# A change to a kernel

A Trainium2 kernel in raw Bass. Each change is traced through the code before it is run; then its result is given, and at the end why.

## The inputs

From the reference program:

~~~python
kernel_name = 'mk_vit_tower_d1_tok_img256_r4_ccaee5'
~~~

The reference program's inputs, by name, type and shape:

~~~text
x: float32 [4, 64, 56, 56]
L0_tok_w1: float32 [192, 64]
L0_tok_b1: float32 [192]
L0_tok_w2: float32 [64, 64]
L0_tok_b2: float32 [64]
L0_tok_pos_emb: float32 [7, 7]
L0_attn_Wq: float32 [64, 64]
L0_attn_Wk: float32 [64, 64]
L0_attn_Wv: float32 [64, 64]
L0_ffn_Wr: float32 [64, 8]
L0_ffn_br: float32 [8]
L0_ffn_W1: float32 [8, 64, 128]
L0_ffn_b1: float32 [8, 128]
L0_ffn_W2: float32 [8, 128, 64]
L0_ffn_b2: float32 [8, 64]
L0_ffn_gamma: float32 [64]
L0_ffn_beta: float32 [64]
~~~

## The kernel

This version passes the check below. Parts that the changes do not touch are left out, as marked.

~~~python
import math
import numpy as np
import concourse.bass as bass
from concourse import mybir
from contextlib import ExitStack
F32 = mybir.dt.float32
F16 = mybir.dt.float16
BF16 = mybir.dt.bfloat16
I32 = mybir.dt.int32
LOW = F16
ALU = mybir.AluOpType
ACT = mybir.ActivationFunctionType
AX = mybir.AxisListType
B, C, HT = 4, 64, 56
WS, NH = 4, 8
WT = WS * WS
NTOK = HT * HT
NW = HT // WS
NPAIR = NW * NW // 2
TILES = -(-NTOK // 128)
UT = 5
UPB = TILES // UT
UNITS = B * UPB
# ... lines 24 to 27 left out
HFL = (NTOK - (UPB - 1) * UTOK) // 2
# ... lines 29 to 73 left out
def vit_tower(nc, x, wts, Wq, Wk, Wv, Wr, br, experts, gamma, beta, cst, out, tok):
    ctx = ExitStack()
    with ctx:
# ... lines 77 to 81 left out
        bank = [two[:, 512 * (i - 3):512 * (i - 3) + 512] if i in (3, 4) else ctx.enter_context(nc.psum_tensor(f"bank{i}", [128, 512], F32)) for i in range(8)]
# ... lines 83 to 105 left out
        def cut(n, dt=F32):
# ... lines 107 to 126 left out
        ln_q = sb("ln_q", [128, UT * C])
# ... lines 128 to 143 left out
        yo = [cut(UT * C).rearrange("p (t c) -> p t c", c=C) for _ in range(2)]
        y2 = [cut(UT * C) for _ in range(2)]
        w2f = ln_q[:, 0:C]
# ... lines 147 to 153 left out
        ln_s3 = [ln_s, cut(6 * UT)]
        ln_c3 = [ln_c[:, :], cut(UT * C)]
# ... lines 156 to 165 left out
        gar, ber = (sb(n, [128, C]) for n in ("gar", "ber"))
        ones = sb("ones", [128, 128])
        S = {n: sem(n) for n in (
# ... lines 169 to 207 left out
            "root_ready",
            "tokens_normed",
            "tokens_transposed",
            "tokens_t_copied",
            "window_phase_done",
            "last_values_moved",
            "glob_weights_centred",
            "glob_products_ready",
            "product_max_ready",
            "product_part_ready",
            "job_computed",
            "job_used",
            "query_high",
            "maxima_ready",
            "energies_ready",
            "exp_ready",
            "step_added",
            "sums_copied",
            "expert_input_ready",
            "expert_input_transposed",
            "expert_input_t_copied",
            "router_step_vector",
            "router_step_tensor",
            "logits_shifted",
            "router_exp_ready",
            "gelu_loaded",
            "second_weights_ready",
            "hidden_sums_ready",
            "hidden_ready",
            "expert_sums_ready",
            "expert_sums_copied",
            "expert_out_ready",
            "expert_out_read",
# ... lines 241 to 246 stand in the diff
        )}
        block = ctx.enter_context(nc.Block())
        class Chain:
            def __init__(self, eng, name):
                self.eng, self.sem, self.n = eng, S[name], 0
            def __call__(self, ins, lag=0, meanwhile=None):
                self.n += 1
                ins.then_inc(self.sem, 1)
                if meanwhile:
                    meanwhile()
                if self.n > lag:
                    self.eng.wait_ge(self.sem, self.n - lag)
            def mark(self, ins):
                self.n += 1
                ins.then_inc(self.sem, 1)
                return self.n
            def done(self, n):
                self.eng.wait_ge(self.sem, n)
        def halves(ap):
            return ap.rearrange("p (n q) -> p n q", q=WT)
        def bc(ap, shape):
            return ap.to_broadcast(shape)
        def tk(ap, c=C):
            return ap.rearrange("p (t c) -> p t c", c=c)
        def half(i):
            return HFL if i % UPB == UPB - 1 else HF
        def unit_tiles(u):
            return slice(u * UT, u * UT + UT)
        PAIRS = UT * NKC
        LEAD = 5
        UNIT_ORDER = ("XXEEEEEVVFMMMVVEVEEVXEEVM"
                      "MMVVVEEEEEVVMMEQEVVMMMVVE"
                      "VMEVEEEVTEEVMMMEVVVXXVV")
# ... lines 280 to 372 left out
                        act, end = start + 410, start + 530
                        exp_end[i, n] = end + HANDOVER_NS
                    elif kind == "M":
                        dve, end = start + 603, start + 685
                    elif kind == "L":
                        dve, end = start + 943, start + 484
                    elif kind == "Q":
                        act = max(act, done + 100) + 360
                        start = max(dve, act + 140)
                        dve, end = start + 400, start + 480
                    elif kind == "T":
                        dve, end = start + 412, start + 483
                        shifted[i] = end + HANDOVER_NS
                    else:
                        dve, end = start + (500, 1110)[part], start + (500, 580)[part]
                    free[k] = end + HANDOVER_NS
            return choice
        bank_of = bank_order()
        job_of, njobs = {}, 0
        for kind, i, n in global_work:
            for part in range(0 if kind == "E" else WRITES[kind]):
                job_of[kind, i, n, part] = njobs
                njobs += 1
        STAGES = 8
        def unit_of(it, stage):
            u = it - stage
            return u if 0 <= u < UNITS else None
        def bands_needed(u):
            b, s_ = u // UPB, u % UPB
            return NW * b + min(NW, -(-UP * (s_ + 1) // (NW // 2)))
        def band_rows(u):
            s_ = u % UPB
            return list(range(8 * UT * s_ // NW, min(NW, 8 * UT * (s_ + 1) // NW)))
# ... lines 406 to 411 stand in the diff
        def _(sp):
            def load_x(b):
                head = HEAD_ROWS if b == 0 else 0
                image = []
                for hf in range(2):
                    off = 4 * (1 - hf)
                    image.append(raw[b % 2][64 * hf:64 * hf + 64, off:off + HT * RW].rearrange("p (r c) -> p r c", c=RW))
                    if head:
                        sp.dma_start(image[hf][:, 0:head, 0:HT], x[b, :, 2:2 + head, :]).then_inc(S["image_head_loaded"], 16)
                for hf, im in enumerate(image):
                    sp.dma_start(im[:, head:HT - 2, 0:HT], x[b, :, 2 + head:HT, :]).then_inc(S[f"image_loaded{b % 2}"], 16)
                    sp.dma_start(im[:, HT - 2:HT, 0:HT], x[b, :, 0:2, :]).then_inc(S[f"image_loaded{b % 2}"], 16)
            sp.dma_start(wt[:, :], wts).then_inc(S["win_weights_loaded"], 16)
            load_x(0)
            load_x(1)
            for d, s in ((wq2, Wq), (wk2, Wk), (wv2, Wv)):
                for hf in range(2):
                    sp.dma_start(d[:, 64 * hf:64 * hf + 64], s).then_inc(S["glob_weights_loaded"], 16)
            sp.dma_start(wr[:, :], Wr).then_inc(S["glob_weights_loaded"], 16)
            sp.dma_start(brr[:, :], br.to_broadcast([B, NE])).then_inc(S["glob_weights_loaded"], 16)
            sp.dma_start(gar[:, :], gamma.to_broadcast([128, C])).then_inc(S["glob_weights_loaded"], 16)
            sp.dma_start(ber[:, :], beta.to_broadcast([128, C])).then_inc(S["glob_weights_loaded"], 16)
            for b in range(2, B):
                sp.wait_ge(S["band_ordered"], NW * (b - 1))
                load_x(b)
            for b in range(B):
                sp.wait_ge(S["tokens_normed"], (b + 1) * UPB)
                sp.wait_ge(S["last_values_moved"], 16 * b + 1)
                sp.dma_start(xvd[64:128, b, :], xv[0:64, (b + 1) * TILES - 1, :]).then_inc(S["last_values_moved"], 16)
            sp.wait_ge(S["window_phase_done"], 1)
            sp.wait_ge(S["expert_chosen"], 2)
            for b in range(B):
                for k in range(2):
# ... lines 445 to 461 stand in the diff
        @block.gpsimd
        def _(g):
            ch = Chain(g, "gpsimd_chain")
            for b in range(B):
                ch(g.memset(xw[:, b * UPB * UC + NPAIR * WT:(b + 1) * UPB * UC], 0.0))
            ch(g.memset(ones[:, :], 1.0))
            g.memset(xvd[:, :, :], 0.0).then_inc(S["last_values_moved"], 1)
            ch(g.memset(nhalf[:, :], -0.5))
            ch(g.memset(valid[:, :], 1.0))
            ch(g.memset(valid[64:128, UT - 1:UT], 0.0))
            ch(g.memset(xv[:, :, 63:64], 1.0))
            ch(g.memset(xv.rearrange("p (b t) c -> p b t c", b=B)[64:128, :, TILES - 1, 63:64], 0.0))
            g.wait_ge(S["consts_loaded"], 16)
            g.tensor_copy(id16[:, :], ident).then_inc(S["setup_done"], 1)
            g.wait_ge(S["setup_done"], 1)
            def wrap(b, r0=0, r1=HT):
                if r1 < HT:
                    g.wait_ge(S["image_head_loaded"], 32)
                else:
                    g.wait_ge(S[f"image_loaded{b % 2}"], 64 * (b // 2 + 1))
                rows = raw[b % 2][64:128, 0:HT * RW].rearrange("p (r c) -> p r c", c=RW)
                ch(g.tensor_copy(rows[:, r0:r1, HT:HT + 2], rows[:, r0:r1, 0:2]))
            def order(b, wi):
                band = raw[b % 2][:, 6 + wi * WS * RW:6 + (wi + 1) * WS * RW].rearrange("p (i c) -> p i c", c=RW)
                src = band[:, :, 0:56].rearrange("p i (m q) -> p m i q", q=8)[:, :, :, 0:4]
                at0 = b * UPB * UC + wi * (NW // 2) * WT
                dst = xw[:, at0:at0 + (NW // 2) * WT].rearrange("p (m i q) -> p m i q", i=WS, q=WS)
                g.tensor_copy(dst, src).then_inc(S["band_ordered"], 1)
                g.wait_ge(S["band_ordered"], NW * b + wi + 1)
            def s_shift(u):
                g.wait_ge(S["scores_max_ready"], 2 * u + 2)
                s = s1.rearrange("p (n k) -> p n k", k=WT)
                g.tensor_tensor(s, s, bc(mx.rearrange("p (n o) -> p n o", o=1), [128, UT * NH, WT]), ALU.subtract).then_inc(S["scores_shifted"], 1)
                g.wait_ge(S["scores_shifted"], u + 1)
            def scale_tokens(u):
                y = ln_s[:, 4 * UT:5 * UT]
                g.wait_ge(S["root_ready"], u + 1)
                if u % UPB == UPB - 1:
                    ch(g.tensor_tensor(y, y, valid[:, :], ALU.mult))
                xvu = xv[:, unit_tiles(u), 0:63]
                g.tensor_tensor(xvu, tk(ln_c[:, :])[:, :, 0:63], bc(y.rearrange("p (t o) -> p t o", o=1), [128, UT, 63]), ALU.mult).then_inc(S["tokens_scaled"], 1)
                if u >= 1:
                    g.wait_ge(S["tokens_transposed"], u)
                if u % UPB == UPB - 1:
                    ch(g.tensor_copy(xnu[:, :, 63:128:64], bc(valid[:, :].rearrange("p (t o) -> p t o", o=1), [128, UT, 2])))
                elif u % UPB == 0 and u:
# ... lines 508 to 513 left out
            def root(n, stats):
                var, y = (stats[:, k * UT:(k + 1) * UT] for k in (3, 4))
                g.wait_ge(S["variance_ready"], n + 1)
                g.tensor_tensor(y, var, nhalf[:, :], ALU.pow).then_inc(S["root_ready"], 1)
            wrap(0, 0, HEAD_ROWS)
            for wi in range(NW):
# ... lines 520 to 522 left out
                if wi == 5:
                    g.wait_ge(S["win_weights_loaded"], NW1)
                    g.tensor_tensor(bias[:, :, :], cs[:, C_EDGE:C_EDGE + TILES * WT].rearrange("p (t k) -> p t k", k=WT),
                                    bc(posq.rearrange("p (o k) -> p o k", o=1), [128, TILES, WT]), ALU.add).then_inc(S["setup_done"], 1)
                    g.wait_ge(S["setup_done"], 2)
            for it in range(UNITS + STAGES):
                u = unit_of(it, 1)
                if u is not None:
                    b, s_ = u // UPB + 1, u % UPB
                    if b < B:
                        if s_ == 0:
                            wrap(b)
                        for wi in range(3 * s_, min(NW, 3 * s_ + 3)):
                            order(b, wi)
                u = unit_of(it, 2)
                if u is not None:
                    s_shift(u)
                u = unit_of(it, 5)
                if u is not None:
                    root(u, ln_s[:, :])
                    scale_tokens(u)
            def add_beta(i):
                g.wait_ge(S["expert_input_ready"], i + 1)
                hu = h[:, unit_tiles(i), :]
                ch(g.tensor_tensor(hu, hu, bc(ber[:, :].rearrange("p (o c) -> p o c", o=1), [128, UT, C]), ALU.add))
            g.wait_ge(S["glob_weights_loaded"], NW2)
            for i in range(UNITS - 2):
                root(UNITS + i, ln_s[:, :])
                add_beta(i)
            root(2 * UNITS - 2, ln_s[:, :])
            add_beta(UNITS - 2)
            root(2 * UNITS - 1, ln_s[:, :])
            add_beta(UNITS - 1)
            def out_rest(u):
                g.wait_ge(S["out_normed"], u + 1)
                y3 = tk(y2[u % 2])
                ch(g.tensor_tensor(y3, y3, bc(gar[:, :].rearrange("p (o c) -> p o c", o=1), [128, UT, C]), ALU.mult))
                if u >= 2:
# ... lines 561 to 570 stand in the diff
            a.dma_start(cs[:, :], cst).then_inc(S["consts_loaded"], 16)
            a.wait_ge(S["win_weights_loaded"], NW1)
            a.wait_ge(S["consts_loaded"], 16)
            ch(a.activation(bqs[:, :], bqc, ACT.Copy, scale=float(1 / math.sqrt(C / NH))))
            def out_t_copy(u):
                a.wait_ge(S["win_out_transposed"], u + 1)
                if u >= 1:
                    a.wait_ge(S["projection_ready"], u)
                a.activation(ots, bank[7][:, 0:384], ACT.Copy).then_inc(S["win_out_t_copied"], 1)
            def place_queries(u):
                a.wait_ge(S["queries_projected"], u + 1)
                if u >= 2:
                    a.wait_ge(S["win_scores_ready"], u - 1)
                for hf in range(2):
                    r = slice(64 * hf, 64 * hf + 64)
                    a.activation(qb[u % 2][r, :, 16 * hf:16 * hf + 16], halves(bank[0][r, 0:UC]), ACT.Identity,
                                 bias=bqs[r, :], scale=float(1 / math.sqrt(C / NH))).then_inc(S["queries_placed"], 1)
            def probs_t_copy(u):
                a.wait_ge(S["probs_transposed"], u + 1)
                if u >= 1:
                    a.wait_ge(S["win_out_ready"], u)
                a.activation(pts.rearrange("p n (w k) -> p n w k", k=WT)[:, :, 0::2, :],
                             two[:, 0:UTOK].rearrange("p (n w k) -> p n w k", w=2, k=WT), ACT.Copy).then_inc(S["probs_t_copied"], 1)
            def bias_keys(u):
                a.wait_ge(S["keys_projected"], u + 1)
                if u >= 1:
                    a.wait_ge(S["key_head_masked"], 8 * u)
                a.activation(kk, bank[1][:, 0:UC], ACT.Identity, bias=bkc).then_inc(S["keys_biased"], 1)
            def win_exp(u):
                a.wait_ge(S["scores_shifted"], u + 1)
                if u >= 1:
                    a.wait_ge(S["probs_transposed"], u)
                a.activation(pn, s1, ACT.Exp).then_inc(S["win_exp_ready"], 1)
            def tokens_t_copy(u):
# ... lines 605 to 665 left out
                    exponentials(i, n)
            unnorm(UNITS - 1)
            for j, (src, dst, n) in enumerate(((3, 4, NE), (3, 4, NE), (17, 18, 2))):
                a.wait_ge(S["logits_shifted"], j + 1)
                a.activation(rt[0:B, 8 * dst:8 * dst + n], rt[0:B, 8 * src:8 * src + n], ACT.Exp).then_inc(S["router_exp_ready"], 1)
            a.activation(gelu1, nhalf[:, 0:1], ACT.Gelu).then_inc(S["gelu_loaded"], 1)
            def input_t_copy(u):
                a.wait_ge(S["expert_input_transposed"], u + 1)
                if u >= 2:
                    a.wait_ge(S["hidden_sums_ready"], 4 * (u - 1))
                a.activation(xt3[u % 2], bank[0][:, 0:HF], ACT.Copy).then_inc(S["expert_input_t_copied"], 1)
            def hidden(u):
                if u >= 2:
                    a.wait_ge(S["expert_sums_ready"], u - 1)
                for k in range(2):
                    for side in range(2):
                        n = 2 * k + side
                        a.wait_ge(S["hidden_sums_ready"], 4 * u + n + 1)
                        bk_ = 2 * (u // UPB) + k
                        a.activation(hs[u % 2][k][:, HF * side:HF * side + HF], bank[2 + n][:, 0:HF], ACT.Gelu, bias=chosen[:, bk_, X_B1:X_B1 + 1])\
                            .then_inc(S["hidden_ready"], 1)
            def sums_copy(u):
                a.wait_ge(S["expert_sums_ready"], u + 1)
                a.wait_ge(S["second_weights_ready"], 3 * (u // UPB) + 3)
                if u >= 2:
                    a.wait_ge(S["expert_out_ready"], u - 1)
                a.activation(ys[u % 2], bank[1][:, 0:HF], ACT.Identity, bias=b2t[:, 2 * (u // UPB) + 1:2 * (u // UPB) + 2]).then_inc(S["expert_sums_copied"], 1)
            input_t_copy(0)
            input_t_copy(1)
            for u in range(UNITS):
                hidden(u)
                if u >= 1:
                    sums_copy(u - 1)
# ... lines 699 to 707 stand in the diff
        def _(t):
            t.wait_ge(S["win_weights_loaded"], NW1)
            t.wait_ge(S["consts_loaded"], 16)
            t.wait_ge(S["setup_done"], 1)
            t.wait_ge(S["buffers_zeroed"], 1)
            t.wait_ge(S["value_bias_ready"], 1)
            t.matmul(bank[7][:, 0:C], an[0:C, :], w2b[0:C, 0:C], start=True, stop=True).then_inc(S["value_bias_projected"], 1)
            def keys(u):
                t.wait_ge(S["band_ordered"], bands_needed(u))
                if u >= 1:
                    t.wait_ge(S["keys_biased"], u)
                t.matmul(bank[1][:, 0:UC], wkb, xw[:, u * UC:(u + 1) * UC], start=True, stop=True).then_inc(S["keys_projected"], 1)
            def queries(u):
                if u >= 3:
                    t.wait_ge(S["win_out_picked"], u - 2)
                t.matmul(bank[0][:, 0:UC], wqb, xw[:, u * UC:(u + 1) * UC], start=True, stop=True).then_inc(S["queries_projected"], 1)
            def values_of_unit(u):
                if u >= 1:
                    t.wait_ge(S["values_copied"], 2 * u)
                if u >= 6:
                    t.wait_ge(S["tokens_t_copied"], u - 5)
                for j in range(UT):
                    for odd in range(2):
                        l = t.matmul(bank[2][64 * odd:64 * odd + 64, C * j:C * j + C], xw[:, u * UC + 64 * j:u * UC + 64 * j + 64],
                                     wvb[:, C * odd:C * odd + C], start=True, stop=True)
                l.then_inc(S["values_projected"], 1)
            def repeat_values(u):
                t.wait_ge(S["values_copied"], 2 * u + 2)
                if u >= 2:
                    t.wait_ge(S["probs_t_copied"], u - 1)
                if u >= 1:
                    t.wait_ge(S["values_placed"], 4 * u)
                for j in range(4):
# ... lines 741 to 789 left out
            def tokens_turn(u):
# ... lines 791 to 794 left out
                for i in range(UT):
                    dst = bank[2][:, :].bitcast(F16)[:, i * 128:i * 128 + 128]
                    if u % UPB * UT + i < UPRIGHT:
                        l = t.transpose(dst, xnu[:, i, :], id16[:, :])
                    else:
                        t.transpose(dst[0:64], xnu[:, i, 64:128], id16[:, :])
                        l = t.transpose(dst[64:128], xnu[:, i, 0:64], id16[:, :])
# ... lines 802 to 848 left out
            def q_max(i, n):
# ... lines 850 to 853 left out
                for side in range(2):
                    r = slice(64 * side, 64 * side + 64)
                    c0 = (i // UPB * TILES + UPRIGHT * side) * 128 + kc * KC
                    t.matmul(pair[side][:, 0:KC], qh[i % 3][r, tt * 128:tt * 128 + 128], xt[r, c0:c0 + KC], start=True, stop=True).then_inc(S["job_computed"], 1)
            def q_max_rest(i):
                bk_ = freed("L", i, 0)
                c0 = (i // UPB * TILES + UPRIGHT) * 128 + NKC * KC
# ... lines 861 to 893 left out
            def energies(i, k):
                if k == 0:
                    t.wait_ge(S["job_used"], job_of["T", i, 1, 0] + 1)
                kt = i // UPB * TILES + k
# ... lines 898 to 912 left out
            def values(i, k):
                s = i * TILES + k
                kt = i // UPB * TILES + k
# ... lines 916 to 918 left out
                if k == TILES - 1:
                    b = i // UPB
                    t.wait_ge(S["last_values_moved"], 16 * (b + 1) + 1)
                    for hf, w in enumerate((xv[:, kt, :], xvd[:, b, :])):
                        l = t.matmul(bank[4][64 * hf:64 * hf + 64, 0:half(i)], w, p32[s % NP][:, 0:half(i)], start=False, stop=True)
                    l.then_inc(S["step_added"], 1)
                    return
                for hf in range(2):
                    l = t.matmul(bank[4][64 * hf:64 * hf + 64, 0:half(i)], xv[:, kt, :], p32[s % NP][:, HF * hf:HF * hf + half(i)], start=k == 0, stop=k == TILES - 1)
                l.then_inc(S["step_added"], 1)
            for kind, i, n in global_work:
                if kind == "E":
                    energies(i, n)
                elif kind == "V":
                    values(i, n)
                elif kind == "M":
                    q_max(i, n)
                elif kind == "L":
                    q_max_rest(i)
                elif kind == "Q":
                    q_proj(i, n)
                elif kind == "T":
                    max_rows(i, n)
                elif kind == "F":
                    finish(i)
                elif kind == "X":
                    tokens_turn(i)
            def keep_warm(bk_, n):
                for _ in range(n):
                    t.matmul(bk_[:, 0:HF], xt[:, 0:128], xt[:, 0:HF], start=True, stop=True)
            t.wait_ge(S["exp_ready"], 2 * UNITS * TILES)
            t.wait_ge(S["expert_input_ready"], UNITS - 1)
            for b in range(B - 1):
# ... lines 952 to 958 stand in the diff
            t.wait_ge(S["router_step_vector"], 1)
            t.matmul(bank[6][0:B, 16:16 + NE], acc3t[0:64, :], wr[:, :], start=True, stop=True).then_inc(S["router_step_tensor"], 1)
            keep_warm(bank[2], 8)
            t.wait_ge(S["router_step_vector"], 2)
            t.matmul(bank[6][0:B, 32:32 + NE], ones[0:B, 0:B], rt[0:B, 0:NE], start=True, stop=True).then_inc(S["router_step_tensor"], 1)
            keep_warm(bank[2], 36)
            t.wait_ge(S["router_step_vector"], 3)
            t.matmul(bank[6][:, 64:64 + 2 * B], ones[0:B, :], gates[0:B, :], start=True, stop=True).then_inc(S["router_step_tensor"], 1)
            def turn_last(u):
                if u >= 1:
                    t.wait_ge(S["expert_input_t_copied"], u)
                for side in range(2):
                    r = slice(64 * side, 64 * side + 64)
                    t.matmul(bank[0][r, 256:HF], x3[:, u * UT + 4, :], ident[:, r], start=True, stop=True)
            def turn(u):
                for j in range(2):
                    pair = x3[:, u * UT + 2 * j:u * UT + 2 * j + 2, :].rearrange("p t c -> p (t c)")
                    l = t.transpose(bank[0][:, 128 * j:128 * j + 128], pair, ident)
                l.then_inc(S["expert_input_transposed"], 1)
            def first(u):
                t.wait_ge(S["expert_input_t_copied"], u + 1)
                if u % UPB == 0:
                    t.wait_ge(S[f"expert_loaded{u // UPB}"], 32)
                for k in range(2):
                    for side in range(2):
                        n = 2 * k + side
                        if u >= 1:
                            t.wait_ge(S["hidden_ready"], 4 * (u - 1) + n + 1)
                        r = slice(64 * side, 64 * side + 64)
                        t.matmul(bank[2 + n][:, 0:HF], chosen[r, 2 * (u // UPB) + k, X_W1:X_W1 + NF], xt3[u % 2][r, :], start=True, stop=True).then_inc(S["hidden_sums_ready"], 1)
            def second(u):
                if u % UPB == 0:
                    t.wait_ge(S["second_weights_ready"], 3 * (u // UPB) + 3)
# ... lines 992 to 994 left out
                for k in range(2):
                    for side in range(2):
                        l = t.matmul(bank[1][64 * side:64 * side + 64, 0:HF], w2s[:, 2 * (u // UPB) + k, :], hs[u % 2][k][:, HF * side:HF * side + HF],
# ... lines 998 to 1013 left out
            for u in range(UNITS + 2):
# ... lines 1015 to 1018 left out
                if u == 0:
                    keep_warm(bank[7], 10)
# ... lines 1021 to 1028 left out
        def _(v_):
# ... lines 1030 to 1032 left out
            def norm_stage(n, j, src, dst, masked, signal=None, meanwhile=None):
                s, m, q, var, y = (ln_s[:, k * UT:(k + 1) * UT] for k in range(5))
                c3, q3 = tk(ln_c[:, :]), tk(ln_q[:, :])
                if j == 0:
                    ch(v.tensor_reduce(s, src, AX.X, ALU.add), 0, meanwhile)
                    ch(v.tensor_scalar(m, s, 1.0 / C, None, ALU.mult), 0, meanwhile)
                elif j == 1:
                    ch(v.tensor_tensor(c3, src, bc(m.rearrange("p (t o) -> p t o", o=1), [128, UT, C]), ALU.subtract), 0, meanwhile)
                elif j == 2:
                    ch(v.tensor_tensor(q3, c3, c3, ALU.mult), 0, meanwhile)
                elif j == 3:
                    ch(v.tensor_reduce(q, q3, AX.X, ALU.add), 0, meanwhile)
                elif j == 4:
                    v.tensor_scalar(var, q, 1.0 / C, EPS, ALU.mult, ALU.add).then_inc(S["variance_ready"], 1)
                else:
                    v.wait_ge(S["root_ready"], n + 1)
                    if masked:
                        ch(v.tensor_tensor(y, y, valid[:, :], ALU.mult))
                    n = dst.shape[-1]
                    l = v.tensor_tensor(dst, c3[:, :, 0:n], bc(y.rearrange("p (t o) -> p t o", o=1), [128, UT, n]), ALU.mult)
# ... lines 1053 to 1056 left out
            def split(src, dst, n):
                ch(v.tensor_copy(dst[:, :, 0:n], src[:, :, 0:n]))
                return v.tensor_tensor(dst[:, :, C:C + n], src[:, :, 0:n], dst[:, :, 0:n], ALU.subtract)
# ... lines 1060 to 1067 left out
            def product_max():
                v.wait_ge(S["glob_products_ready"], 2)
                ch(v.tensor_scalar(wvx[:, 0:64], bank[1][:, 128:192], float(C) ** -0.5, None, ALU.mult))
                ch(v.tensor_tensor(wvx[:, 64:66], cs[:, C_ID + 63:C_ID + 65], cs[:, C_ID + 127:C_ID + 129], ALU.add))
# ... lines 1072 to 1077 left out
            def product_parts():
# ... lines 1079 to 1081 left out
                ch(v.tensor_scalar(an[:, :], an[:, :], sc[:, 2:3], None, ALU.mult))
# ... lines 1083 to 1096 left out
            for n, b_ in enumerate(vb):
                l = v.tensor_copy(b_[:, :, C:C + NH], bc(cs[:, C_BLOCK:C_BLOCK + NH].rearrange("p (o h) -> p o h", o=1), [128, 2 * UP, NH]))
# ... lines 1099 to 1103 left out
            ch(v.tensor_reduce(w2m[:, :, C:WO], w2m[:, :, 0:C], AX.X, ALU.add))
            v.tensor_scalar(w2m[:, :, C:WO], w2m[:, :, C:WO], 1.0 / C, None, ALU.mult).then_inc(S["output_mean_ready"], 1)
            v.wait_ge(S["value_bias_projected"], 1)
            ch(v.tensor_tensor(b2r, bank[7][:, 0:C], b2r, ALU.add))
            ch(v.tensor_reduce(b2m, b2r, AX.X, ALU.add))
            v.tensor_scalar(b2m, b2m, 1.0 / C, None, ALU.mult).then_inc(S["residual_ready"], 1)
            def biased_scores(u):
# ... lines 1111 to 1115 left out
                t0 = u % UPB * UT
                for i, n in ((0, 4), (1, 1)):
                    dst = s1[:, 512 * i:512 * i + 128 * n].rearrange("p (t h k) -> p t h k", h=NH, k=WT)
                    src = bank[5 + i][:, 0:128 * n].rearrange("p (t h k) -> p t h k", h=NH, k=WT)
                    bb = bc(bias[:, t0 + 4 * i:t0 + 4 * i + n, :].rearrange("p t (o k) -> p t o k", o=1), [128, n, NH, WT])
                    l = v.tensor_tensor(dst, src, bb, ALU.add)
# ... lines 1122 to 1130 left out
            def residual(u):
                v.wait_ge(S["projection_ready"], u + 1)
                hu = h[:, unit_tiles(u), :]
                pr = bank[7][:, 0:UT * WO].rearrange("p (t c) -> p t c", c=WO)
                v.tensor_scalar(m_.rearrange("p (t o) -> p t o", o=1), pr[:, :, C:WO], b2m, None, ALU.add).then_inc(S["means_ready"], 1)
                v.tensor_tensor(hu, pr[:, :, 0:C],
                                bc(b2r.rearrange("p (o c) -> p o c", o=1), [128, UT, C]), ALU.add).then_inc(S["residual_ready"], 1)
            def out_scale(u):
                v.wait_ge(S["win_out_ready"], u + 1)
                sums = bank[0][:, 0:UT * (C + NH)].rearrange("p (t c) -> p t c", c=C + NH)
                return ch.mark(v.reciprocal(tk(rden, NH), sums[:, :, C:C + NH]))
            def normed_out(u, scaled):
# ... lines 1143 to 1146 left out
                v.tensor_tensor(o[:, 0:UT * C].rearrange("p (t h d) -> p t h d", h=NH, d=8), sums[:, :, 0:C].rearrange("p t (h d) -> p t h d", d=8),
                                bc(rden.rearrange("p (t h o) -> p t h o", h=NH, o=1), [128, UT, NH, 8]), ALU.mult).then_inc(S["win_out_picked"], 1)
            def head_key(u, hh):
                v.tensor_scalar(km[:, :, hh, :], halves(kk), cs[:, C_HEAD + hh:C_HEAD + hh + 1], None, ALU.mult).then_inc(S["key_head_masked"], 1)
            s_, m_, q_, var_ = (ln_s[:, k * UT:(k + 1) * UT] for k in range(4))
            c3_, q3_ = tk(ln_c[:, :]), tk(ln_q[:, :])
            def local_round(it):
# ... lines 1154 to 1164 left out
                if ul is not None:
                    hu = h[:, unit_tiles(ul), :]
# ... lines 1167 to 1174 left out
                if ul is not None:
# ... lines 1176 to 1179 left out
                    centred = ch.mark(v.tensor_tensor(c3_, hu, bc(m_.rearrange("p (t o) -> p t o", o=1), [128, UT, C]), ALU.subtract))
# ... lines 1181 to 1183 left out
                if ul is not None:
                    ch.done(centred)
                    squared = ch.mark(v.tensor_tensor(q3_, c3_, c3_, ALU.mult))
                masks(2)
                if ul is not None:
                    ch.done(squared)
                    summed = ch.mark(v.tensor_reduce(q_, q3_, AX.X, ALU.add))
                masks(4)
                if ul is not None:
                    ch.done(summed)
                    v.tensor_scalar(var_, q_, 1.0 / C, EPS, ALU.mult, ALU.add).then_inc(S["variance_ready"], 1)
# ... lines 1195 to 1222 left out
            def q_shift(i, n):
# ... lines 1224 to 1226 left out
                v.tensor_tensor(qh[i % 3][32:64, c], out_bank("T", i, n)[32 + 64 * n:64 + 64 * n, 0:w], qh[i % 3][32:64, c], ALU.add).then_inc(S["job_used"], 1)
            def top(i):
# ... lines 1229 to 1232 left out
                v.tensor_scalar(zm[:, :, 63:64], mq.rearrange("p (t o) -> p t o", o=1), -1.0, None, ALU.mult).then_inc(S["maxima_ready"], 1)
            def close(i):
                a3_ = tk(att)
                rd3 = rd.rearrange("p (t o) -> p t o", o=1)
                for part, tt, n in ((0, 3, 2), (1, 0, 3)):
# ... lines 1238 to 1240 left out
                    v.tensor_tensor(a3_[:, tt:tt + n, :], pr[:, :, 0:C], bc(rd3[:, tt:tt + n, :], [128, n, C]), ALU.mult).then_inc(S["job_used"], 1)
                v.wait_ge(S["job_used"], job_of["F", i, 0, 1] + 1)
                hu = h[:, unit_tiles(i), :]
                ch(v.tensor_tensor(hu, hu, a3_, ALU.add))
            def close_norm(i, j):
                norm_stage(UNITS + i, j, h[:, unit_tiles(i), :], x3[:, unit_tiles(i), :], i % UPB == UPB - 1, S["expert_input_ready"])
            def image_sums(i):
                b = i // UPB
                v.wait_ge(S["expert_input_ready"], i + 1)
                dst = ln_q[:, 0:C] if i % UPB else acc3[:, b, :]
                ch(v.tensor_reduce(dst, x3[:, unit_tiles(i), :].rearrange("p t c -> p c t"), AX.X, ALU.add))
                if i % UPB:
                    ch(v.tensor_tensor(acc3[:, b, :], acc3[:, b, :], dst, ALU.add))
            for kind, i, n in global_work:
# ... lines 1255 to 1268 left out
                elif kind == "V" and i >= 1:
# ... lines 1270 to 1276 left out
                    elif (r, k) == (3, GROUP - 1) and (i - 1) // UPB < B - 1:
# ... lines 1278 to 1281 left out
            v.tensor_scalar(acc3t[0:64, :], bank[4][0:64, 384:384 + B], 1.0 / NTOK, None, ALU.mult).then_inc(S["router_step_vector"], 1)
            v.wait_ge(S["router_step_tensor"], 2)
            R = lambda j, n=NE: rt[0:B, 8 * j:8 * j + n]
            ch(v.tensor_tensor(R(1), bank[6][0:B, 16:16 + NE], brr[:, :], ALU.add))
            def softmax(src, dst, k):
# ... lines 1287 to 1289 left out
                ch(v.tensor_reduce(R(5, 1), R(4), AX.X, ALU.add))
                ch(v.reciprocal(R(6, 1), R(5, 1)))
                return v.tensor_scalar(dst, R(4), R(6, 1), None, ALU.mult)
# ... lines 1293 to 1295 left out
            ch(v.tensor_scalar(R(9), R(7), CAPACITY / NTOK, 1.0, ALU.mult, ALU.min))
            ch(v.tensor_tensor(R(9), R(9), R(0), ALU.mult))
# ... lines 1298 to 1300 left out
            for k in range(2):
                hot = R(12 + k)
                ch(v.scalar_tensor_tensor(R(14), R(1), R(10)[:, k:k + 1], rank, ALU.is_equal, ALU.mult))
                ch(v.tensor_reduce(R(15, 1), R(14), AX.X, ALU.max))
                v.tensor_scalar(chosen_at[:, k:k + 1], R(15, 1), -1.0, float(NE), ALU.mult, ALU.add).then_inc(S["expert_chosen"], 1)
                if k == 0:
                    ch(v.tensor_scalar(hot, rank, R(15, 1), None, ALU.is_equal))
                    ch(v.scalar_tensor_tensor(R(1), hot, -2.0, R(1), ALU.mult, ALU.add))
            v.tensor_scalar(R(17, 2), R(10)[:, 0:2], R(10)[:, 0:1], None, ALU.subtract).then_inc(S["logits_shifted"], 1)
            v.wait_ge(S["router_exp_ready"], 3)
            ch(v.tensor_reduce(R(5, 1), R(18, 2), AX.X, ALU.add))
            ch(v.reciprocal(R(6, 1), R(5, 1)))
            ch(v.tensor_scalar(R(19, 2), R(18, 2), R(6, 1), None, ALU.mult))
            diag = bc(cs[0:B, C_DIAG:C_DIAG + B].rearrange("p (b o) -> p b o", o=1), [B, B, 2])
            v.tensor_tensor(gates[0:B, :].rearrange("p (b k) -> p b k", k=2), bc(R(19, 2).rearrange("p (o k) -> p o k", o=1), [B, B, 2]), diag, ALU.mult)\
                .then_inc(S["router_step_vector"], 1)
            v.wait_ge(S["router_step_tensor"], 4)
            ch(v.tensor_copy(gate, bank[6][:, 64:64 + 2 * B]))
            def weigh(b):
                v.wait_ge(S[f"expert_loaded{b}"], 32)
                w = chosen[:, 2 * b:2 * b + 2, X_W2:X_W2 + 2 * C].rearrange("p n (w c) -> p n w c", c=C)
                ch(v.tensor_reduce(expert_mean.rearrange("p (n w) -> p n w", w=2), w, AX.X, ALU.add))
                ch(v.tensor_scalar(expert_mean, expert_mean, 1.0 / C, None, ALU.mult))
                for k in range(2):
                    n = 2 * b + k
                    gt = gate[:, n:n + 1]
                    v.tensor_scalar(w2s[:, n, :], chosen[:, n, X_W2:X_W2 + C], expert_mean[:, 2 * k:2 * k + 1], gt, ALU.subtract, ALU.mult).then_inc(S["second_weights_ready"], 1)
                    ch(v.tensor_scalar(b2t[:, n:n + 1], chosen[:, n, X_B2T:X_B2T + 1], expert_mean[:, 2 * k + 1:2 * k + 2], gt, ALU.subtract, ALU.mult))
                v.tensor_tensor(b2t[:, 2 * b + 1:2 * b + 2], b2t[:, 2 * b:2 * b + 1], b2t[:, 2 * b + 1:2 * b + 2], ALU.add).then_inc(S["second_weights_ready"], 1)
            weigh(0)
            def norm_tail(u):
                y = ln_s3[u % 2][:, 4 * UT:5 * UT]
                v.wait_ge(S["root_ready"], 2 * UNITS + u + 1)
                if u >= 2:
                    v.wait_ge(S["out_ready"], u - 1)
                v.tensor_tensor(tk(y2[u % 2]), tk(ln_c3[u % 2]), bc(y.rearrange("p (t o) -> p t o", o=1), [128, UT, C]), ALU.mult)\
                    .then_inc(S["out_normed"], 1)
            for u in range(UNITS):
                if u // UPB + 1 < B and u % UPB == 2:
                    weigh(u // UPB + 1)
                v.wait_ge(S["expert_out_ready"], u + 1)
                if u >= 2:
                    v.wait_ge(S["out_normed"], u - 1)
                q, var = (ln_s3[u % 2][:, k * UT:(k + 1) * UT] for k in (2, 3))
                c3, q3 = tk(ln_c3[u % 2]), tk(ln_q[:, :])
                l = v.tensor_tensor(c3, bank[6 + u % 2][:, 0:UT * C].rearrange("p (t c) -> p t c", c=C), x3[:, unit_tiles(u), :], ALU.add)
                l.then_inc(S["expert_out_read"], 1)
                v.wait_ge(S["expert_out_read"], u + 1)
                ch(v.tensor_tensor(q3, c3, c3, ALU.mult))
                ch(v.tensor_reduce(q, q3, AX.X, ALU.add))
# ... lines 1351 to 1364 stand in the diff
    from concourse.bass_utils import run_bass_kernel_spmd as run
    a = {k: np.asarray(v) for k, v in i.items()}
    w1 = a["L0_tok_w1"].reshape(C, 3, C)
    b1 = a["L0_tok_b1"].reshape(C, 3)
    he = np.arange(C).reshape(C // NH, NH).T.reshape(-1)
    wts = np.zeros((128, W_END), a["x"].dtype)
    for hf in range(2):
        r = slice(64 * hf, 64 * hf + 64)
        for c, m in ((W_Q, w1[:, 0]), (W_K, w1[:, 1])):
            wts[r, c + 64 * hf:c + 64 * hf + 64] = m.T
        wts[r, W_O + WO * hf:W_O + WO * hf + C] = a["L0_tok_w2"].T
        wts[r, W_BQ], wts[r, W_BK] = b1[:, 0], b1[:, 1]
        heads = w1[he, 2].T.reshape(C, 4, 2, 8)
        for odd in range(2):
            wts[r, W_V + 64 * odd + 32 * hf:W_V + 64 * odd + 32 * hf + 32] = heads[:, :, odd].reshape(C, 32)
    wts[0:C, W_BV] = b1[he, 2]
    wts[:, W_B2:W_B2 + C] = a["L0_tok_b2"]
    for q in range(WT):
        wts[q::WT, W_POS:W_POS + WT] = a["L0_tok_pos_emb"][3 - q // WS:7 - q // WS, 3 - q % WS:7 - q % WS].reshape(-1)
    experts = np.zeros((NE, 128, X_END), a["x"].dtype)
    for hf in range(2):
        experts[:, 64 * hf:64 * hf + 64, X_W1:X_W1 + NF] = a["L0_ffn_W1"]
    experts[:, :, X_W2:X_W2 + C] = a["L0_ffn_W2"]
    experts[:, :, X_B2:X_B2 + C] = a["L0_ffn_b2"][:, None, :]
    experts[:, :, X_B1] = a["L0_ffn_b1"]
    experts[:, :, X_B2T] = np.tile(a["L0_ffn_b2"], (1, 2))
    given = {
        "x": a["x"], "wts": wts, "Wq": a["L0_attn_Wq"], "Wk": a["L0_attn_Wk"], "Wv": a["L0_attn_Wv"],
        "Wr": a["L0_ffn_Wr"], "br": a["L0_ffn_br"].reshape(1, NE), "experts": experts, "gamma": a["L0_ffn_gamma"].reshape(1, C), "beta": a["L0_ffn_beta"].reshape(1, C), "cst": constants(),
    }
    nc = bacc.Bacc("TRN2", target_bir_lowering=False, num_devices=1)
    arrays, args = {}, []
    for name in _W:
# ... lines 1398 to 1400 left out
    args.append(nc.dram_tensor("tokens", (B, TILES * 128, C), F32, kind="Internal").ap())
# ... lines 1402 to 1404 left out
~~~

## The check

Each version is built for the chip and then run in the instruction-level simulator with its race detector on. The run must end, and the outputs must be finite and agree with the reference within bounds. A version can fail by a data race, a semaphore race, a deadlock, NaN or inf, wrong values, a read of memory that it has not written, or a refusal by the build. The simulator fills memory that was never written with NaN and refuses most reads of bytes that still belong to an earlier tile.

## Change 1, to the kernel above

~~~diff
--- before.py
+++ after.py
@@ -241,6 +241,8 @@
             "out_normed",
             "out_ready",
             "out_stored",
+            "last_out_ready",
+            "last_tokens_out0", "last_tokens_out1",
             "image_head_loaded",
             "image_loaded0", "image_loaded1",
             "tokens_out0", "tokens_out1",
@@ -406,6 +408,8 @@
         def band(b, a_):
             return (out[b].rearrange("(a i b j) c -> a b i (j c)", a=NW, i=WS, b=NW)[a_],
                     tok[b].rearrange("(n i j) c -> n i (j c)", i=WS, j=WS)[a_ * NW:(a_ + 1) * NW])
+        def unit_rows(u):
+            return tok[u // UPB].rearrange("(t p) c -> p t c", p=128)[:, u % UPB * UT:u % UPB * UT + UT, :]
         def out_bank(kind, i, n, part=0):
             return bank[bank_of[kind, i, n, part]]
         @block.sync
@@ -445,17 +449,22 @@
                     e = sp.value_load(chosen_at[b:b + 1, k:k + 1], min_val=0, max_val=NE - 1)
                     sp.dma_start(chosen[:, 2 * b + k, :], experts[bass.ds(e, 1)].rearrange("e p c -> p (e c)")).then_inc(S[f"expert_loaded{b}"], 16)
             def bands(u):
-                sp.wait_ge(S[f"tokens_out{u % 2}"], 16 * (u // 2 + 1))
-                for a_ in band_rows(u)[0::2 if u == UNITS - 1 else 1]:
+                if u < UNITS - 2:
+                    sp.wait_ge(S[f"tokens_out{u % 2}"], 16 * (u // 2 + 1))
+                else:
+                    sp.wait_ge(S["last_tokens_out0"], 16)
+                for a_ in band_rows(u):
                     dst, src = band(u // UPB, a_)
                     sp.dma_start(dst, src).then_inc(S["out_stored"], 16)
-            for u in range(UNITS):
+            for u in range(UNITS - 2):
                 sp.wait_ge(S["out_ready"], u + 1)
-                dst = tok[u // UPB].rearrange("(t p) c -> p t c", p=128)[:, u % UPB * UT:u % UPB * UT + UT, :]
-                sp.dma_start(dst, yo[u % 2]).then_inc(S[f"tokens_out{u % 2}"], 16)
-                if 1 <= u < UNITS - 1:
+                sp.dma_start(unit_rows(u), yo[u % 2]).then_inc(S[f"tokens_out{u % 2}"], 16)
+                if 1 <= u < UNITS - 3:
                     bands(u - 1)
-            bands(UNITS - 1)
+            sp.wait_ge(S["last_out_ready"], 2)
+            sp.dma_start(unit_rows(UNITS - 2), yo[UNITS % 2]).then_inc(S["last_tokens_out0"], 16)
+            for u in (UNITS - 3, UNITS - 2):
+                bands(u)
             sp.wait_ge(S["out_stored"], 16 * B * NW)
         NW1 = 16
         NW2 = 16 * (6 + 4)
@@ -561,10 +570,13 @@
                     g.wait_ge(S[f"tokens_out{u % 2}"], 16 * (u // 2))
                 g.tensor_tensor(yo[u % 2], y3, h[:, unit_tiles(u), :], ALU.add).then_inc(S["out_ready"], 1)
                 g.wait_ge(S["out_ready"], u + 1)
-            for u in range(UNITS):
+            for u in range(UNITS - 2):
                 root(2 * UNITS + u, ln_s3[u % 2])
                 if u >= 1:
                     out_rest(u - 1)
+            root(3 * UNITS - 2, ln_s3[UNITS % 2])
+            root(3 * UNITS - 1, ln_s3[1 - UNITS % 2])
+            out_rest(UNITS - 3)
         @block.scalar
         def _(a):
             ch = Chain(a, "scalar_chain")
@@ -699,9 +711,11 @@
                 if u + 2 < UNITS:
                     input_t_copy(u + 2)
             sums_copy(UNITS - 1)
-            for u in (UNITS - 2, UNITS - 1):
-                a.wait_ge(S[f"tokens_out{u % 2}"], 16 * (u // 2 + 1))
-                for a_ in band_rows(u)[1::2] if u == UNITS - 1 else band_rows(u):
+            a.wait_ge(S["last_out_ready"], 1)
+            a.dma_start(unit_rows(UNITS - 1), tk(ln_c3[1])).then_inc(S["last_tokens_out1"], 16)
+            for u, landed in ((UNITS - 4, "tokens_out0"), (UNITS - 1, "last_tokens_out1")):
+                a.wait_ge(S[landed], 16 * (u // 2 + 1) if u < UNITS - 2 else 16)
+                for a_ in band_rows(u):
                     dst, src = band(B - 1, a_)
                     a.dma_start(dst, src).then_inc(S["out_stored"], 16)
         @block.tensor
@@ -952,7 +966,7 @@
                 t.matmul(bank[4][0:64, 384 + b:385 + b], acc3[:, b, :], ones[:, 0:1], start=True, stop=True)
             for i in range(TILES):
                 if i == TILES - UT:
-                    keep_warm(bank[2], 18)
+                    keep_warm(bank[2], 7)
                     t.wait_ge(S["expert_input_ready"], UNITS)
                 l = t.matmul(bank[4][0:64, 383 + B:384 + B], x3[:, (B - 1) * TILES + i, :], ones[:, 0:1], start=i == 0, stop=i == TILES - 1)
             l.then_inc(S["router_step_tensor"], 1)
@@ -1351,14 +1365,19 @@
                 v.tensor_scalar(var, q, 1.0 / C, EPS, ALU.mult, ALU.add).then_inc(S["variance_ready"], 1)
                 if u >= 1:
                     norm_tail(u - 1)
+            gains = bc(gar[:, :].rearrange("p (o c) -> p o c", o=1), [128, UT, C])
             u = UNITS - 1
-            norm_tail(u)
+            y3, y = tk(ln_q[:, :]), ln_s3[1][:, 4 * UT:5 * UT]
+            v.wait_ge(S["root_ready"], 3 * UNITS)
+            ch(v.tensor_tensor(y3, tk(ln_c3[1]), bc(y.rearrange("p (t o) -> p t o", o=1), [128, UT, C]), ALU.mult))
+            ch(v.tensor_tensor(y3, y3, gains, ALU.mult))
+            v.tensor_tensor(tk(ln_c3[1]), y3, h[:, unit_tiles(u), :], ALU.add).then_inc(S["last_out_ready"], 1)
+            u = UNITS - 2
+            y3 = tk(y2[0])
             v.wait_ge(S["out_normed"], u + 1)
-            y3 = tk(y2[u % 2])
-            ch(v.tensor_tensor(y3, y3, bc(gar[:, :].rearrange("p (o c) -> p o c", o=1), [128, UT, C]), ALU.mult))
-            v.wait_ge(S[f"tokens_out{u % 2}"], 16 * (u // 2))
-            v.wait_ge(S["out_ready"], u)
-            v.tensor_tensor(yo[u % 2], y3, h[:, unit_tiles(u), :], ALU.add).then_inc(S["out_ready"], 1)
+            ch(v.tensor_tensor(y3, y3, gains, ALU.mult))
+            v.wait_ge(S["tokens_out0"], 16 * (u // 2))
+            v.tensor_tensor(yo[0], y3, h[:, unit_tiles(u), :], ALU.add).then_inc(S["last_out_ready"], 1)
 _W = ["x", "wts", "Wq", "Wk", "Wv", "Wr", "br", "experts", "gamma", "beta", "cst"]
 def kernel(**i):
     import concourse.bacc as bacc
~~~

### Trace

1. The diff in order.
   - Semaphores `last_out_ready`, `last_tokens_out0` and `last_tokens_out1` are added.
   - `unit_rows(u)` names the DRAM rows of `tok` for unit u.
   - SP: `bands` takes all rows of a unit and waits differently for u >= UNITS-2. The store loop stops at 17, and unit 18 is stored under `last_tokens_out0`. `bands(17)` and `bands(18)` follow.
   - GpSimd: the output loop covers u < 18, then two roots, then `out_rest(17)`.
   - ACT: stores unit 19 from `ln_c3[1]`, then moves the bands of units 16 and 19.
   - TensorE: `keep_warm` goes from 18 to 7 matmuls on `bank[2]`.
   - VectorE: finishes unit 19 in `ln_q` and `ln_c3[1]`, then unit 18 in `y2[0]` and `yo[0]`.

2. Numbers. TILES = 25, UT = 5, UPB = 5, UNITS = 20, NW = 14. Unit u stores tokens 640·s to 640·(s+1) of its image, with s = u % 5. A band `a_` reads 14 windows of 16 tokens, that is tokens 224·a_ to 224·(a_+1). `band_rows` gives s=0: 0,1; s=1: 2,3,4; s=2: 5,6,7; s=3: 8,9,10; s=4: 11,12,13. The first band of s=1 reads from 448, of s=2 from 1120, of s=3 from 1792 and of s=4 from 2464. Each starts inside the preceding unit, so every unit's bands for s >= 1 need two stores.

3. Does `out_stored` still reach 16·B·NW = 896? SP runs `bands(u - 1)` for u = 1 to 16, that is units 0 to 15, then 17 and 18. ACT runs 16 and 19. All 20 units appear once, 56 bands, 896. The final wait can be met.

4. VectorE, unit 19. The last loop trip (u = 19) writes `ln_c3[1]`, squares into `ln_q`, reduces through `ch`, signals the variance and runs `norm_tail(18)`. Then `root_ready` >= 60 is awaited. GpSimd gives `root(58)` and `root(59)` on `ln_s3[0]` and `ln_s3[1]`, counts 59 and 60. The write into `ln_q` follows the reduction that read it, which `ch` waited for with lag 0. The write into `ln_c3[1]` follows the multiply that read it, also closed by `ch`. All operands are SBUF float32 tiles of [128, 5, 64], legal for VectorE.

5. VectorE, unit 18. `v.wait_ge(S["out_normed"], 19)` covers its own `norm_tail(18)`. `y2[0]` was last read by GpSimd in `out_rest(16)`, and `norm_tail(18)` waits `out_ready` >= 17, so that read is over. `yo[0]` held unit 16; `v.wait_ge(S["tokens_out0"], 16 * (u // 2))` is 144, nine even stores 0 to 16. That closes the write-after-read on `yo[0]`.

6. Can the engines block each other? GpSimd `out_rest(16)` needs `out_normed` 17, from `norm_tail(16)` in VectorE trip 17. `root(58)` needs the variance of trip 18, which needs only `norm_tail(17)` before it in trip order and `out_ready` 16. `norm_tail(18)` needs `out_ready` 17, already given by `out_rest(16)`. `out_rest(17)` comes after both roots, with `out_normed` 18 long given. SP's u = 17 trip needs `out_ready` 18, which `out_rest(17)` gives. Nothing circular appears.

7. `last_out_ready`: both increments come from VectorE, the first for unit 19, the second for unit 18. ACT's `>= 1` and SP's `>= 2` are therefore met by the intended ones. `last_tokens_out0` and `last_tokens_out1` each have one DMA and one full wait of 16.

8. SP `bands(17)` (tokens 1120 to 1792) needs units 16 and 17. `tokens_out1` >= 144 is unit 17. Unit 16: SP has waited `last_out_ready` >= 2, whose second increment follows VectorE's `tokens_out0` >= 144. Both are covered. `bands(18)` (1792 to 2464) needs units 17 and 18: `last_tokens_out0` >= 16 covers 18, and 17 was awaited just before.

9. ACT, unit 16: tokens 448 to 1120 need units 15 and 16. The wait is `tokens_out0` >= 144, unit 16. Is unit 15 covered? No wait on `tokens_out1` reaches ACT. Both stores go out on SP, unit 15 first, each with slowest dim 128, so k = 16. The Trainium skill's DMA page says that an engine's semaphore increment is strongly ordered after every earlier write from that SDMA engine, and that only the full count means everything landed; it also warns that completion is not FIFO per issuing engine when k differs. Here k is 16 for both, on the same engines, so the full count for unit 16 stands behind unit 15's writes. This holds only because both stores were issued on one row before the increment.

10. ACT, unit 19: rows 11, 12, 13. Row 11 reads tokens 2464 to 2688. `unit_rows(18)` is tiles 15 to 19, tokens 1920 to 2560. So 2464 to 2560 belong to unit 18, stored by SP: `sp.dma_start(unit_rows(UNITS - 2), yo[UNITS % 2]).then_inc(S["last_tokens_out0"], 16)`. What does ACT wait for before this band? `last_out_ready` >= 1 (unit 19 computed), `tokens_out0` >= 144 (unit 16), `last_tokens_out1` >= 16 (unit 19 landed). None is `last_tokens_out0`.

11. Could another path order it? SP issues the unit 18 store only after `last_out_ready` >= 2, which VectorE raises after the value ACT waits for. ACT waits nothing from SP after that. The strong-order argument of step 9 fails as well: this store may be issued on SP after ACT's store, so ACT's increments need not follow it. The removed lines show what went away: ACT used to wait on `tokens_out0` for unit 18, 160, but of unit 19 it moved only band 12; band 11 was read on SP after the full count of unit 19's store, which was issued on SP behind unit 18's. Now the DRAM write of tokens 2464 to 2560 and ACT's read of row 11 are unordered.

12. Remaining: the 7 `keep_warm` matmuls only overwrite `bank[2]` as before. `gar` is loaded long before. No growth of space beyond three semaphores.

13. Weighing. Steps 8 and 9 close. Step 10 does not: band 11 of image 3 on ACT reads tokens that unit 18's store on SP writes, with no semaphore between them. The missing order is in the program itself, whatever the timing, and a race detector should report it. Stale or unwritten `tokens` data would be only its later consequence. The forecast is a data race in DRAM.

Verdict before the run: it fails with a data race (chance of passing: 6 in 100).

### Result

The version failed with a data race.

~~~text
RaceCondition: Single-core race (core 0)
READ(tokens) without proper synchronization with prior op WRITE(tokens) that updates last_tokens_out0 to 16, but this READ only waited on last_tokens_out0 >= 0. Both are SDMA packets (numbered per (queue, engine) ring, over the whole run, in the order their producers registered them): prior is packets on HWDGE queue of SP (qSPDynamicHW) engines 0,1,2,3,4,5,6,7,8,9,10,11,12,13,14,15 (#103 on engine 0); current is packets on HWDGE queue of Activation (qActDynamicHW) engines 0,1,2,3,4,5,6,7,8,9,10,11,12,13 (#5 on engine 0): different DMA queues, and nothing but a waited semaphore orders packets a [cut]
Prior Instruction I-306 :  SP DMACopy wait:S[last_out_ready]>=2 out=[dt.float32@tokens_set+737280:[[64, 128], [8192, 5], [1, 64]]] in=[dt.float32@scr_set+13072:[[22300, 128], [64, 5], [1, 64]]] queue=qSPDynamicHW mode=Copy oob_is_err=True cce_op=AluOpType.bypass single_packet=False ant_dge_precooked=True  update:S[last_tokens_out0]+=16
Current Instruction I-4497 : ACT DMACopy wait:S[last_tokens_out1]>=16 out=[dt.float32@out_set+759808:[[256, 14], [3584, 4], [1, 256]]] in=[dt.float32@tokens_set+772096:[[256, 56], [1, 1], [1, 256]]] queue=qActDynamicHW mode=Copy oob_is_err=True cce_op=AluOpType.bypass single_packet=False ant_dge_precooked=False  update:S[out_stored]+=16
~~~

## Trying a fix

Step 10 found this fault. Prior I-306 is SP's store of unit 18 under `last_tokens_out0`, and current I-4497 is ACT's read of band 11, offset 772096 in `tokens`, which waited only for `last_tokens_out1` >= 16. ACT has to wait for `last_tokens_out0` too.

~~~diff
--- before.py
+++ after.py
@@ -716,4 +716,6 @@
             for u, landed in ((UNITS - 4, "tokens_out0"), (UNITS - 1, "last_tokens_out1")):
                 a.wait_ge(S[landed], 16 * (u // 2 + 1) if u < UNITS - 2 else 16)
+                if u == UNITS - 1:
+                    a.wait_ge(S["last_tokens_out0"], 16)
                 for a_ in band_rows(u):
                     dst, src = band(B - 1, a_)
~~~

The full count of 16 puts unit 18's store before band 11's read, and unit 19's own wait stays. SP issues that store after `last_out_ready` >= 2, which needs nothing from ACT's bands, so no cycle arises. No count changes: `out_stored` still reaches 896. The units 16 bands ran before the reported read without a report. A second fault hidden in the tail is the remaining risk, and a small one. Chance of passing: 93 in 100.

The patched version passed the check.

The run confirms that the added full wait cures the fault; the patched version was not run on a chip. Only band 11 needs it, so the wait also holds back bands 12 and 13. No other printed place needs mending.

## Why change 1 failed

The rule comes from the Trainium skill's DMA page: a DMA that reads what another DMA writes needs the writer's full completion count awaited before it is issued, or something that is raised only after the writer has landed. Before the change, band 11 was read on SP after the full count of unit 19's store, which stood behind unit 18's writes on the same row as in step 9; ACT awaited `tokens_out0` for unit 18 ahead of unit 18's bands, and its one band of unit 19 was band 12. Moving band 11 and unit 19's store to ACT, with unit 18's store on SP under a new semaphore that ACT does not await, took that order away. A chip could copy stale `tokens` bytes into `out`; this was not run.

The trace in hindsight. Step 10 decided it.

Step 6 is false in "needs only `norm_tail(17)` before it in trip order and `out_ready` 16". In trip 18 the variance is signalled before `norm_tail(u - 1)`, so what precedes it is `norm_tail(16)`, with `out_ready` 15. The absence of a cycle stands.

Step 9's answer for unit 15 is borne out in the checker: the patched version passed with no wait on `tokens_out1` in ACT.

Step 12's "`gar` is loaded long before" holds on printed lines: GpSimd passes `g.wait_ge(S["glob_weights_loaded"], NW2)`, the count of all ten loads, before the roots whose `root_ready` VectorE awaits.

To carry over. When stores and their readers are split over two DMA issuing engines, compute the rows each read covers, and check that the landing of every store that overlaps them, neighbouring units included, is ordered before the read. The reading engine can wait for that store's full count, or for something that is raised only after the store has landed, as for unit 15 here.
